# A change to a kernel

A Trainium2 kernel in raw Bass. Each change is traced through the code before it is run; then its result is given, and at the end why.

## The inputs

From the reference program:

~~~python
kernel_name = 'mk_early_fusion_d1_tok_img768_r4_623f56'
~~~

The reference program's inputs, by name, type and shape:

~~~text
x: float32 [32, 3, 112, 112]
txt: float32 [32, 32, 192]
L0_tok_pl_w: float32 [192, 3, 16, 16]
L0_tok_pl_b: float32 [192]
L0_tok_pl_dw: float32 [192, 1, 3, 3]
L0_tok_pl_pw: float32 [192, 192, 1, 1]
L0_tok_pl_pwb: float32 [192]
L0_tok_pg_w1: float32 [192, 768, 1, 1]
L0_tok_pg_b1: float32 [192]
L0_tok_pg_dw: float32 [192, 1, 3, 3]
L0_tok_pg_pw: float32 [192, 192, 1, 1]
L0_tok_pg_pwb: float32 [192]
L0_tok_pg_w2: float32 [192, 192, 1, 1]
L0_tok_pg_b2: float32 [192]
L0_tok_alpha: float32 [1, 192, 1, 1]
L0_tok_f1_dw: float32 [192, 1, 3, 3]
L0_tok_f1_pw: float32 [192, 192, 1, 1]
L0_tok_f1_pwb: float32 [192]
L0_tok_f2_dw: float32 [192, 1, 3, 3]
L0_tok_f2_pw: float32 [192, 192, 1, 1]
L0_tok_f2_pwb: float32 [192]
L0_tok_f3_dw: float32 [192, 1, 3, 3]
L0_tok_f3_pw: float32 [192, 192, 1, 1]
L0_tok_f3_pwb: float32 [192]
L0_tok_ln_g: float32 [192]
L0_tok_ln_b: float32 [192]
L0_tok_cls: float32 [1, 1, 192]
L0_attn_w_norm1: float32 [192]
L0_attn_W_in: float32 [384, 192]
L0_attn_W_gate: float32 [384, 192]
L0_attn_W_xproj: float32 [128, 384]
L0_attn_W_dt: float32 [384, 96]
L0_attn_b_dt: float32 [384]
L0_attn_A_log: float32 [384, 16]
L0_attn_D_skip: float32 [384]
L0_attn_W_out: float32 [192, 384]
L0_attn_w_ffn_norm: float32 [192]
L0_attn_W_up: float32 [512, 192]
L0_attn_W_gate_ffn: float32 [512, 192]
L0_attn_W_down: float32 [192, 512]
L0_ffn_ln1_g: float32 [192]
L0_ffn_ln1_b: float32 [192]
L0_ffn_in_proj_w: float32 [576, 192]
L0_ffn_in_proj_b: float32 [576]
L0_ffn_out_proj_w: float32 [192, 192]
L0_ffn_out_proj_b: float32 [192]
L0_ffn_ln2_g: float32 [192]
L0_ffn_ln2_b: float32 [192]
L0_ffn_router_w: float32 [8, 192]
L0_ffn_router_b: float32 [8]
L0_ffn_w1: float32 [8, 192, 768]
L0_ffn_b1: float32 [8, 768]
L0_ffn_w2: float32 [8, 768, 192]
L0_ffn_b2: float32 [8, 192]
~~~

## The kernel

This version passes the check below. Parts that the changes do not touch are left out, as marked.

~~~python
import itertools
from contextlib import ExitStack
import numpy as np
import concourse.bass as bass
from concourse import mybir
F32 = mybir.dt.float32
BF16 = mybir.dt.bfloat16
I32 = mybir.dt.int32
ALU = mybir.AluOpType
ACT = mybir.ActivationFunctionType
AX = mybir.AxisListType
B = 32
D = 192
HD = D // 2
# ... lines 15 to 17 left out
S = 1 + PATCHES + TXT
# ... lines 19 to 23 left out
    def __init__(self, eng, sem, base=0):
        self.eng, self.sem, self.base, self.n = eng, sem, base, 0
# ... lines 26 to 33 left out
def stack(base, *tensors):
    at = {}
    for name, size in tensors:
        at[name] = base
        base += -(-size // 32) * 32
    return at, base
# ... lines 40 to 55 left out
V_DSKIP = 111
# ... lines 57 to 61 left out
V_N = 125
CH = 4
# ... lines 64 to 76 left out
def tokenizer(nc, ctx, at, ps, H, vec, ident, eye, xcol, w_pl, w_pg, had, pw_mix, w96, vecs, pwb_row, lng_row, lnb_row, cls_row, txt):
    if True:
        def sb(name, shape, dt=F32):
            return nc.alloc_sbuf_tensor_at(name, shape, dt, offset=at[name])
        sems = []
        def sem(name):
            sems.append(ctx.enter_context(nc.semaphore(name)))
            return sems[-1]
# ... lines 85 to 102 left out
        TWO, PAIRS = ROW * GRID + PATCHES, IM // 2
        T0 = P1[0:TWO].rearrange("p k n -> p (k n)")[:, 0:CH * PAIRS * D].rearrange("p (b c) -> p b c", b=CH * PAIRS)
        rows = sb("rows", [TWO, 3, D])
# ... lines 106 to 296 left out
        def scalar(act, tail):
# ... lines 298 to 310 left out
            for k in range(2):
                own.did(act.activation(gate[:, 4 + k:5 + k], vec[0:HD, V_PG_B2 + k:V_PG_B2 + k + 1], ACT.Copy,
                                       scale=gate[:, k:k + 1]))
                n = own.did(act.activation(gate[:, 6 + k:7 + k], vec[0:HD, V_PL_PWB + k:V_PL_PWB + k + 1], ACT.Copy,
                                           scale=gate[:, 2 + k:3 + k]))
# ... lines 316 to 405 left out
        def vector(v, tail):
# ... lines 407 to 444 left out
            def third_sums(c):
                v.wait_ge(s_lr, c + 1)
# ... lines 447 to 473 left out
        def gpsimd(g, tail):
# ... lines 475 to 496 left out
            for w in range(WAVES):
# ... lines 498 to 512 left out
                if 0 <= w - 2 < CH:
# ... lines 514 to 518 left out
                    i.then_inc(s_lr, 1)
# ... lines 520 to 522 left out
        tok = Stage()
        tok.sync, tok.tensor, tok.scalar, tok.vector, tok.gpsimd, tok.sems = sync, tensor, scalar, vector, gpsimd, sems
        tok.s_out, tok.s_cls, tok.s_t0, tok.s_lr, tok.s_sum, tok.s_tapped, tok.s_dwf, tok.s_t1 = s_out, s_cls, s_t0, s_lr, s_sum, s_tapped, s_dwf, s_t1
        return tok
G = 4
N = G * S
ROUNDS = B // G
INNER = 384
NI = INNER // 128
STATE = 16
FFN = 512
NF = FFN // 128
EXPERTS = 8
TILES = B * S * 2 // 128 + EXPERTS - 1
RW = 208
# ... lines 538 to 542 left out
HEADS = 12
DH = 16
DFF = 768
KF = DFF // 128
U32 = mybir.dt.uint32
GROUPS = ((0, 8), (8, 28), (28, 32))
def attention_front(nc, ctx, at, ps, H, vec, ident, w_qk, w_v, w_ao, w_r, rows_c, cst):
    def sb(name, shape, dt=F32):
        return nc.alloc_sbuf_tensor_at(name, shape, dt, offset=at[name])
    def sem(name):
        return ctx.enter_context(nc.semaphore(name))
# ... lines 554 to 561 left out
    s_w = sem("c_w"); s_cst = sem("c_cst"); s_qb = sem("c_qb"); s_x2 = sem("c_x2s"); s_tr = sem("c_tr"); s_x2T = sem("c_x2T")
# ... lines 563 to 565 left out
    def loads(sp):
        for dst, src in ((wqk, w_qk), (wv, w_v), (wao, w_ao), (wr, w_r), (cs, cst)):
            sp.dma_start(dst[:], src).then_inc(s_w, 16)
        sp.dma_start(bro[:], rows_c.rearrange("(a n) -> a n", a=1).broadcast_to([S, 2 * D + EXPERTS])).then_inc(s_w, 16)
    def fills(g):
        g.memset(nh[:], -0.5).then_inc(s_nh, 1)
        g.memset(V[:], 1.0).then_inc(s_cst, 1)
        g.memset(kB[:], 0.0).then_inc(s_cst, 1)
        g.memset(XS[:], 0.0).then_inc(s_cst, 1)
        g.memset(inc[:], 0.0).then_inc(s_cst, 1)
# ... lines 576 to 611 left out
    def scale_bias(act):
        act.activation(qb[:], vec[:, V_QB:V_QB + 3], ACT.Copy, scale=0.25).then_inc(s_qb, 1)
        act.wait_ge(s_qb, 1)
    def keep_rows(act, j, place):
        for k in range(2):
            act.wait_ge(s_tr, j * 2 + (k + 1))
            act.activation(x2T[:, k, :], ps[0:HD, place(f"RT{k}"), 0:N], ACT.Identity, bias=vec[0:HD, V_LN1_B + k:V_LN1_B + k + 1],
                           scale=vec[0:HD, V_LN1_G + k:V_LN1_G + k + 1]).then_inc(s_x2T, 1)
    def keep_queries(act, j, par, place):
        for m_ in range(3):
            act.wait_ge(s_q, j * 3 + (m_ + 1))
            act.activation(qT[:, par, m_, :], ps[:, place(f"Q{m_}"), 0:N], ACT.Identity, bias=qb[:, m_:m_ + 1],
                           scale=0.25).then_inc(s_qT, 1)
# ... lines 625 to 642 left out
    fr.s_w, fr.s_cst, fr.s_x2, fr.s_tr, fr.s_x2T, fr.s_q, fr.s_k, fr.s_qT, fr.s_kT, fr.s_v, fr.s_V, fr.s_r1 = (
        s_w, s_cst, s_x2, s_tr, s_x2T, s_q, s_k, s_qT, s_kT, s_v, s_V, s_r1)
# ... lines 645 to 648 left out
def mamba(nc, ctx, block, at, ps, tok, fr, H, vec, ident, w_zg, w_x, w_dt, a_log, w_o, w_ug, w_dn, onehot, b_d, xs):
    if True:
        def sb(name, shape, dt=F32):
            return nc.alloc_sbuf_tensor_at(name, shape, dt, offset=at[name])
        def sem(name):
# ... lines 654 to 663 stand in the diff
        RING = 4
# ... lines 665 to 676 stand in the diff
        SIDE, SIDE0, BANK_A, BANK_C, BANK_Y = 2, 6, 0, 2, 4
        HALF = NI * N // 2
# ... lines 679 to 700 stand in the diff
        def bank(name):
            return SIDE0 + PLACE[name] % SIDE
        WIDE = {f"{w_}{m}": BANK_Y + (2 * m + k) % 4 for m in range(FFN // 128) for k, w_ in enumerate("GU")}
        WIDE.update(N0=BANK_Y, N1=BANK_Y + 1)
        def is_last(p):
            return isinstance(p, int) and p == ROUNDS - 1
        def wide(name, p):
            return WIDE[name] if is_last(p) else bank(name)
        def program(engine, scan_first, step, pre, post, ending, side_first=False, done=(), late=lambda: None):
# ... lines 710 to 734 left out
        def _(sp):
# ... lines 736 to 744 left out
            for j in range(ROUNDS):
                par = j % 2
                sp.wait_ge(s_Bs, j + 1)
                if j >= 2:
                    sp.wait_ge(s_bx, (j - 1) * STATE)
                sp.dma_start(b_d[par], Bs[:]).then_inc(s_bd, 16)
                sp.wait_ge(s_bd, 16 * (j + 1))
                for g in range(STATE // GROUP):
                    rows = slice(g * GROUP, (g + 1) * GROUP)
                    sp.dma_start(Bb[:, par, rows, :],
                                 b_d[par, rows, :].rearrange("(a s) n -> a s n", a=1).broadcast_to([128, GROUP, N])).then_inc(s_Bb[g], 16)
                if j == 0:
                    sp.wait_ge(tok.s_out[CH - 1], 32)
# ... lines 758 to 760 left out
                    for s_ in tok.sems:
                        sp.sem_clear(s_)
                part = BUCKET_ROWS // ROUNDS
                sp.dma_start(xs[j * part:(j + 1) * part, :].rearrange("(n p) c -> p n c", p=128),
                             zero[:].rearrange("p (a c) -> p a c", a=1).broadcast_to([128, part // 128, RW])).then_inc(s_zf, 16)
            sp.wait_ge(s_dt, ROUNDS)
            sp.wait_ge(s_P3, ROUNDS)
# ... lines 768 to 772 left out
        def _(pe):
            def free(name, mine, other):
                n = PLACE[name]
                side = SIDE_TILES[n][1]
                for back in range(1, len(SIDE_TILES) // SIDE + 1):
# ... lines 778 to 784 stand in the diff
                    if not isinstance(index, int) or index >= 0:
                        pe.wait_ge(s_free, index * per + at)
                    return
            def turn(src, names, done, mine, other):
                for k in range(2):
                    free(names[k], mine, other)
# ... lines 791 to 800 left out
            def step_size(name, m, j, other):
                free(name, j, other)
                pe.matmul(ps[:, bank(name), 0:N], wdt[:, m * 128:(m + 1) * 128], dtin[:], start=True, stop=True).then_inc(s_dtp, 1)
            def pre(j, par, s, other):
                if s == 2:
                    pe.wait_ge(s_hn, j + 1)
                    turn(hn, ("RT0", "RT1"), s_tr, j, other)
                if s in (3, 4, 5):
                    m = s - 3
                    if m == 0:
                        pe.wait_ge(s_cst, 1)
                        pe.wait_ge(s_hT, j * 2 + 2)
                    free(f"RI{m}", j, other)
# ... lines 814 to 825 stand in the diff
                    step_size("D1", 1, j, other)
                if s == 9:
                    step_size("D2", 2, j, other)
            def post(p, par, s, other):
                if s == 1:
                    pe.wait_ge(s_y, p + 1)
                    for h in range(2):
                        free(f"O{h}", p, other)
                        for q in range(2):
                            c = (2 * h + q) * S
                            for k in range(NI):
                                mm = pe.matmul(ps[0:S, bank(f"O{h}"), q * D:(q + 1) * D], y[:, k * N + c:k * N + c + S], wo[:, k, :],
                                               start=k == 0, stop=k == NI - 1)
# ... lines 839 to 851 stand in the diff
                if s == 14:
                    pe.wait_ge(s_av, p * 4 + 4)
                    for h in range(2):
                        if not is_last(p):
                            free(f"N{h}", p, other)
# ... lines 857 to 862 left out
            def spread_c(i, par, t):
                at_least(pe, s_hc, i * STATE + t - 1)
                if t % STATE == 0:
                    pe.wait_ge(s_P3, i + t // STATE + 1)
                pe.matmul(ps[:, BANK_C + t % 2, 0:N], sel[:, t % STATE, :], P3[:, (par + t // STATE) % 2, :],
                          start=True, stop=True).then_inc(s_pc, 1)
            def first():
                pe.wait_ge(tok.s_t0, CH * IM // 4)
                pe.sem_inc(s_left, 1)
# ... lines 872 to 881 stand in the diff
                mm.then_inc(s_ys, 1)
# ... lines 883 to 889 stand in the diff
            EARLY = (2, 3, 4)
            def tail(point):
                for s in {"first gates": (2, 3), "second gates": (4,)}[point]:
# ... lines 893 to 920 left out
        def _(act):
            def keep_turned(dst, names, v_, done, kept, j):
                high = slice(64, 128)
                act.wait_ge(done, j * 2 + 1)
                act.activation(dst[:, 0, :], ps[:, bank(names[0]), 0:N], ACT.Identity, bias=0.0, scale=vec[:, v_:v_ + 1]).then_inc(kept, 1)
# ... lines 926 to 932 left out
            def softplus_in(j, m):
                if isinstance(j, int) and j == 0 and m == 0:
                    act.wait_ge(s_cst, 2)
# ... lines 936 to 944 stand in the diff
            def pre(j, par, s, other):
                if s == 0:
                    if isinstance(j, int) and j == 0:
                        act.wait_ge(s_r1, 1)
                    for q in range(G):
                        h_, b = rows_of(j, q)
                        a = act.activation(hn[:, q, :], h_, ACT.Identity, bias=nb12[:, b], scale=r12[:, b])
                    a.then_inc(s_hn, 1)
                if s == 2:
                    keep_turned(hT, ("RT0", "RT1"), V_H_NORM, s_tr, s_hT, j)
# ... lines 955 to 972 stand in the diff
                if s == 9:
                    softplus_in(j, 2)
                    act.wait_ge(s_xd, j * 3 + 3)
                    act.activation(f2(u[:]), f2(ax[:]), ACT.Exp, scale=-1.0).then_inc(s_u, 1)
                if s == 11 and other is None:
                    logarithm(j)
                if s == 14:
                    if other is not None:
                        act.wait_ge(s_x1, other * 2 + 2)
                    for q in range(G):
                        h_, b = rows_of(j, q)
                        act.activation(xl[:, par, q, :], h_, ACT.Identity, bias=nb1[:, b], scale=r1[:, b]).then_inc(s_xl, 1)
            def post(p, par, s, other):
                if s in (3, 4):
# ... lines 987 to 990 left out
                    if h == 1:
                        act.wait_ge(s_sq, p * G + G)
                        act.activation(ms[:], ss[:], ACT.Copy, bias=1e-6, scale=1.0 / D).then_inc(s_ms, 1)
                if s == 5:
                    act.wait_ge(s_rr, p + 1)
                    for q in range(G):
# ... lines 997 to 1004 stand in the diff
                    if m == 1 and other is not None:
                        logarithm(other)
                    act.wait_ge(s_g, p * 4 + (m + 1))
                    act.activation(th[:, m % 2, :], ps[:, wide(f"G{m}", p), 0:N], ACT.Tanh, scale=0.5).then_inc(s_th, 1)
            def decays(i, par, t):
                for h, parts in ((0, ((0, 0, G, 0), (1, 0, G // 2, N))), (1, ((1, G // 2, G, 0), (2, 0, G, N // 2)))):
                    at_least(act, s_scan, 2 * (i * STATE + t) + (h - 1))
# ... lines 1012 to 1018 left out
                    a.then_inc(s_ab, 1)
            def first():
                act.sem_inc(s_left, 1)
                act.wait_ge(s_A2, 1)
                act.activation(f2(A[:]), f2(A[:]), ACT.Exp).then_inc(s_A, 1)
                act.wait_ge(s_A, 1)
                act.activation(f2(A[:]), f2(A[:]), ACT.Copy, scale=-1.0).then_inc(s_A, 1)
                act.wait_ge(s_A, 2)
# ... lines 1027 to 1041 stand in the diff
                fr.scale_bias(act)
                fr.keep_rows(act, 0, fr.place)
                post(last, 1, 7, None)
                post(last, 1, 10, None)
                post(last, 1, 11, None)
                act.wait_ge(fr.s_cst, 4)
# ... lines 1048 to 1056 left out
        def _(v):
# ... lines 1058 to 1060 left out
            def chunk_stats(c):
                a = slice(c * IM, (c + 1) * IM)
                v.wait_ge(tok.s_out[c], 32)
# ... lines 1064 to 1072 left out
                own.need(own.n)
                v.sem_inc(s_var, 1)
            def pre(j, par, s, other):
                if s in (3, 4, 5):
# ... lines 1077 to 1088 stand in the diff
                    v.wait_ge(s_w1, 1)
                    v.tensor_tensor(f2(ax[:]), f2(u[:]), f2(ax[:]), ALU.subtract).then_inc(s_sp, 1)
                    v.wait_ge(s_sp, 1)
                    v.tensor_tensor(f2(ax[:]), f2(ax[:]), f2(rl[:]), ALU.add).then_inc(s_sp, 1)
                    v.wait_ge(s_sp, 2)
                    v.wait_ge(s_c1, 1)
                    v.wait_ge(tok.s_sum, 8 * 2 * CH)
# ... lines 1096 to 1107 stand in the diff
                    for h in range(2):
                        v.wait_ge(s_o, p * 2 + (h + 1))
                        v.tensor_tensor(x1[:, 2 * h:2 * h + 2, :], xl[:, par, 2 * h:2 * h + 2, :],
                                        ps[0:S, bank(f"O{h}"), 0:2 * D].rearrange("p (j c) -> p j c", j=2), ALU.add).then_inc(s_x1, 1)
                if s in (10, 11, 12, 13):
# ... lines 1113 to 1117 left out
                    v.scalar_tensor_tensor(av[:, m, :], th[:, m % 2, :], 0.5, ps[:, wide(f"U{m}", p), 0:N], ALU.mult, ALU.mult).then_inc(s_av, 1)
# ... lines 1119 to 1125 left out
            def scan(i, t):
                for h in range(2):
                    v.wait_ge(s_ab, 2 * (i * STATE + t) + (h + 1))
                    if h == 0:
                        v.wait_ge(s_bx, i * STATE + (t + 1))
                        at_least(v, s_ys, i * STATE + (t - LONG + 1))
                    c = slice(h * HALF, (h + 1) * HALF)
                    v.tensor_tensor_scan(f2(hs[:, t % LONG])[:, c], ps[:, BANK_A + h, 0:HALF], f2(Bx[:, t % RING])[:, c],
                                         0.0, ALU.mult, ALU.add).then_inc(s_scan, 1)
            def first():
                v.sem_inc(s_left, 1)
                scan(0, 0)
            def step(i, par, s, last):
                v.wait_ge(s_scan, 2 * (i * STATE + s) + 2)
                v.wait_ge(s_pc, i * STATE + (s + 1))
# ... lines 1141 to 1148 stand in the diff
                if point == "last but one taps":
                    v.wait_ge(tok.s_cls, 32)
                    chunk_stats(0)
# ... lines 1152 to 1158 stand in the diff
                if point == "last taps":
# ... lines 1160 to 1165 stand in the diff
            v.sem_inc(s_H, 2)
            pre(0, 0, 6, None)
            v.wait_ge(s_wA, 16)
            v.tensor_scalar(f2(A[:]), f2(A[:]), 80.0, None, ALU.min).then_inc(s_A2, 1)
# ... lines 1170 to 1176 stand in the diff
                post(last, 1, 1, None)
                v.wait_ge(fr.s_r1, 1)
                fr.rows_in(v, 0)
                v.wait_ge(s_H, 2 * ROUNDS)
# ... lines 1181 to 1192 left out
                v.wait_ge(fr.s_cst, 4)
# ... lines 1194 to 1196 left out
        def _(g):
            def chunk_roots(c):
                a = slice(c * IM, (c + 1) * IM)
                g.wait_ge(s_var, c + 1)
                g.tensor_tensor(root[:, :, a], root[:, :, a], nh[:], ALU.pow).then_inc(s_root, 1)
                g.wait_ge(s_root, c + 1)
                g.tensor_tensor(nb[:, :, a], root[:, :, a], negm[:, a].rearrange("p (a b) -> p a b", a=1).broadcast_to([S, 2, IM]),
                                ALU.mult).then_inc(s_r1, 1)
# ... lines 1205 to 1211 stand in the diff
                    g.tensor_scalar(f2(ax[:]), f2(u[:]), 1.0, -1.0, ALU.add, ALU.add).then_inc(s_w1, 1)
                    g.wait_ge(s_w1, j + 1)
                    g.tensor_tensor(f2(ax[:]), f2(u[:]), f2(ax[:]), ALU.subtract).then_inc(s_sp, 1)
                    g.wait_ge(s_sp, j * 2 + 1)
                    g.tensor_tensor(f2(ax[:]), f2(ax[:]), f2(rl[:]), ALU.add).then_inc(s_sp, 1)
                if s == 11:
                    g.wait_ge(s_c1, j + 1)
                    g.wait_ge(s_sp, j * 2 + 2)
                    g.tensor_tensor(f2(dt[:, par]), f2(ax[:]), f2(lnw[:]), ALU.add).then_inc(s_dt, 1)
# ... lines 1221 to 1232 left out
            def inputs(i, par, t):
# ... lines 1234 to 1239 left out
                g.tensor_tensor(Bx[:, t % RING], dtz[:, p],
                                Bb[:, p, t % STATE, :].rearrange("p (a n) -> p a n", a=1).broadcast_to([128, NI, N]),
                                ALU.mult).then_inc(s_bx, 1)
            def first():
                g.wait_ge(tok.s_tapped, CH)
                g.wait_ge(tok.s_dwf[2], CH)
# ... lines 1246 to 1261 left out
            def ending(last):
                g.wait_ge(s_bx, ROUNDS * STATE)
# ... lines 1264 to 1274 left out
FIRST = 12
FULL_ROUNDS = 4
assert (FULL_ROUNDS * G * S * 2 - EXPERTS * 127) // 128 >= FIRST
def attention(nc, ctx, block, at, ps, fr, left, H, out, xs, W1, W2, te, to, ident, vec, w1d, w2d, b2d):
    if True:
        def sb(name, shape, dt=F32):
            return nc.alloc_sbuf_tensor_at(name, shape, dt, offset=at[name])
        def sem(name):
            return ctx.enter_context(nc.semaphore(name))
        mv, r1, r12, nh, wqk, wv, wao, wr, bro, cs = fr.mv, fr.r1, fr.r12, fr.nh, fr.wqk, fr.wv, fr.wao, fr.wr, fr.bro, fr.cs
        kB, V, XS, inc, turned, x2, x2T, qT = fr.kB, fr.V, fr.XS, fr.inc, fr.turned, fr.x2, fr.x2T, fr.qT
        s_w, s_cst, s_x2, s_tr, s_x2T, s_q, s_k, s_qT, s_kT, s_v, s_V, s_r1 = (
# ... lines 1287 to 1305 left out
        s_PTv = sem("c_PTv"); s_av = sem("c_av"); s_rc = sem("c_rc"); s_ao = sem("c_ao"); s_at = sem("c_at"); s_aoT = sem("c_aoT"); s_op = sem("c_op")
# ... lines 1307 to 1322 left out
        def bank(name):
            return SIDE0 + PLACE[name] % 2
# ... lines 1325 to 1335 left out
        def program(engine, step, front, norm=lambda p, par, q: None, route=lambda i, par, q: None):
# ... lines 1337 to 1346 left out
        def _(sp):
# ... lines 1348 to 1358 left out
            sp.dma_start(ex.b2[:], b2d.rearrange("(a e) d -> a e d", a=1).broadcast_to([128, EXPERTS, D])).then_inc(s_b2, 16)
# ... lines 1360 to 1377 left out
        def _(pe):
            pe.wait_ge(s_cst, 4)
# ... lines 1380 to 1382 left out
            def free(name, i):
                n = PLACE[name]
                for k in range(n - 2, n - 2 - len(SIDE_TILES), -2):
                    _, off, s_free, per, at = SIDE_TILES[k]
                    r = i + off if k >= 0 else i - 1 + off
                    if is_round(r):
                        pe.wait_ge(s_free, r * per + at)
                        return
# ... lines 1391 to 1526 left out
        def _(act):
# ... lines 1528 to 1535 left out
            def route(i, par, q):
                if q == 0 and is_round(i - 2):
                    for k in range(2):
                        act.wait_ge(s_nt, (i - 2) * 2 + (k + 1))
                        act.activation(xnT[:, k, :], ps[0:HD, bank(f"NT{k}"), 0:N], ACT.Identity,
                                       bias=vec[0:HD, V_LN2_B + k:V_LN2_B + k + 1],
                                       scale=vec[0:HD, V_LN2_G + k:V_LN2_G + k + 1]).then_inc(s_xnT, 1)
# ... lines 1543 to 1870 left out
def experts(nc, ctx, at, ps, out, W1, W2, te, to, ident, vec, xs, s_s, s_tab, s_b2):
    if True:
        def sb(name, shape, dt=F32):
            return nc.alloc_sbuf_tensor_at(name, shape, dt, offset=at[name])
        def sem(name):
            return ctx.enter_context(nc.semaphore(name))
        xg = sb("xg", [128, 2, RW]); xT = sb("xT", [HD + 1, 2, 2, 128]); hb = sb("hb", [128, 2, DFF])
        hT = sb("hT_", [128, 2, KF, 128]); yb = sb("yb", [128, 2, D]); yt = sb("yt", [128, 4, D]); b2 = sb("b2", [128, EXPERTS, D])
# ... lines 1879 to 1881 left out
        s_cst = sem("e_cst"); s_tx = sem("e_tx"); s_xT = sem("e_xT"); s_h = sem("e_h"); s_ge = sem("e_ge"); s_cp = sem("e_cp")
# ... lines 1883 to 1917 left out
        def tensor(pe):
# ... lines 1919 to 1929 left out
            def up(j, p, e):
                pe.wait_ge(s_xT, j + 1)
                if isinstance(j, int) and j == 0:
                    pe.wait_ge(s_cst, 1)
# ... lines 1934 to 1947 left out
            def down(j, p, e, between):
# ... lines 1949 to 1955 left out
                mm.then_inc(s_y, 1)
# ... lines 1957 to 1994 left out
        def vector(v):
            t = Stage()
            def ones():
                v.memset(xT[HD:HD + 1], 1.0).then_inc(s_cst, 1)
# ... lines 1999 to 2004 left out
            def step(j, p4):
                p = p4 % 2
                e_out = expert(j - 1) if is_tile(j - 1) else None
                if is_tile(j):
                    v.wait_ge(s_ht, j + 1)
                    v.tensor_copy(hT[:, p].rearrange("p (a k) n -> p a (k n)", a=2), ps[:, FLIPPED:FLIPPED + 2, 0:384]).then_inc(s_hT, 1)
# ... lines 2011 to 2014 left out
                if is_tile(j - 1):
                    n = (p4 + 3) % 4
                    v.wait_ge(s_y, j)
# ... lines 2018 to 2055 left out
def _paired(first, second):
    import numpy as np
    first, second = np.asarray(first).T, np.asarray(second).T
# ... lines 2059 to 2079 left out
def _layout(x):
# ... lines 2081 to 2097 left out
    cols += [thirds(t["attn_b_dt"]), thirds(t["attn_D_skip"]), thirds(_heads(bq)), thirds(_heads(bk)), np.arange(128, dtype=f32)[:, None]]
    cols += [_two_thirds(t["attn_w_norm1"]), _two_thirds(t["attn_w_ffn_norm"])]
    a["vecs"] = np.concatenate(cols, axis=1)
    a["pwb_row"], a["lng_row"], a["lnb_row"] = t["tok_f3_pwb"], t["tok_ln_g"], t["tok_ln_b"]
    a["cls_row"] = np.broadcast_to(t["tok_cls"].reshape(1, 192), (32, 192))
    a["txt"] = t["txt"]
# ... lines 2104 to 2116 stand in the diff
    a["w_v"], a["w_ao"], a["w_r"] = rows(wv, 96), rows(t["ffn_out_proj_w"], 96), rows(t["ffn_router_w"], 96)
    a["rows_c"] = np.concatenate([bv, t["ffn_out_proj_b"], t["ffn_router_b"]])
    w1 = np.zeros((97, 2, 8, 768), f32)
    w1[0:96] = t["ffn_w1"].reshape(8, 2, 96, 768).transpose(2, 1, 0, 3)
# ... lines 2121 to 2125 left out
    before = np.triu(np.ones((s, s), f32), 1)
# ... lines 2127 to 2133 left out
def places(base):
    F, NS = 4, 3 * N * 4
    shared, base = stack(-(-base // 32) * 32, ("vec", V_N * F), ("b_id", 128 * F), ("te", (TILES + 1) * F),
                         ("to", (TILES + 1) * F))
    pad, half = PADN * F, NP * 2 * F
    dense = 2 * IM * ROW * GRID * F
    early, over = stack(base, ("wp", 6 * D * F), ("hd", 2 * PIX * F), ("wc", KT * 2 * D * F), ("pwm", 3 * D * F), ("xc", 2 * KT * NP * F),
                        ("D1", 3 * NP * F), ("LS", half), ("G2", half), ("TG", half), ("PF0", 2 * pad), ("PF1", 2 * pad))
# ... lines 2142 to 2149 stand in the diff
    assert early["xc"] <= first["diag"] and first["diag"] + 9 * HD * F <= first["wzg"] and first["wzg"] <= early["D1"]
    assert top <= late["L2"] and first["Bb"] < early["PF0"]
    scan, top = stack(top, ("Bx", 4 * NS))
    assert top <= late["L2"]
    more, top = stack(late["L2"], ("z", 2 * NS), ("P3", 2 * N * 2), ("Pm", N * 2), ("A", NI * STATE * F), ("wo", NI * D * F), ("wdn", NF * D * F))
    assert top <= late["prod"]
    rest, top = stack(late["prod"], ("dt", 2 * NS), ("dtz", 2 * NS), ("xl", 2 * G * D * F))
    assert top <= late["DF0"]
    states, top = stack(top, ("hs", 4 * NS))
    assert top <= late["rows"]
    post, top = stack(top, ("y", NS), ("x1", G * D * F), ("hf", G * D * F), ("hfT", 2 * N * F), ("th", 2 * N * F), ("av", NF * N * F),
# ... lines 2161 to 2166 left out
    front, top = stack(base, ("wqk", 12 * 128 * F), ("wv", 2 * D * F), ("wao", 2 * D * F), ("wr", 2 * EXPERTS * F),
# ... lines 2168 to 2171 left out
    routing, top = stack(top, ("c_x", 2 * D * F), ("ao", 2 * D * F), ("aoT", 4 * S * F), ("XN", 2 * G * D * F),
# ... lines 2173 to 2177 left out
    top = max(top, first["Bb"])
    heads, top = stack(top, ("c_inc", EXPERTS * (G + 1) * F), ("kB", 24 * N * F), ("XS", 2 * G * RW * F))
    assert top <= scan["Bx"]
    heads2, top = stack(top, ("E", 2 * HEADS * S * F), ("PT", 2 * HEADS * S * F))
    w_experts, end = stack(top, ("W1", 2 * EXPERTS * DFF * F), ("W2", KF * EXPERTS * D * F))
    tiles, top = stack(heads["kB"], ("xg", 2 * RW * F), ("xT", 4 * 128 * F), ("yb", 2 * D * F), ("yt", 4 * D * F), ("b2", EXPERTS * D * F),
                       ("tail", 4 * (EXPERTS + 1) * F), ("dest", 4 * F))
    assert top <= heads["kB"] + 12 * N * F
    tiles2, top = stack(heads["kB"] + 12 * N * F, ("hb", 2 * DFF * F), ("hT_", 2 * KF * 128 * F), ("XS2", G * RW * F))
    assert top <= heads["XS"]
    table_, top = stack(front["wqk"], ("XS3", G * RW * F), ("c_le2", (TILES + 1 - FIRST) * EXPERTS * F))
    assert top <= front["wv"]
    table1, top = stack(front["c_stats"], ("c_le1", FIRST * EXPERTS * F), ("c_fl", EXPERTS * F), ("c_t1", EXPERTS * F))
# ... lines 2191 to 2195 left out
def program(nc, io):
    xs = nc.dram_tensor("buckets", (BUCKET_ROWS, RW), F32, kind="Internal").ap()
    b_d = nc.dram_tensor("b_rows", (2, STATE, N), F32, kind="Internal").ap()
    with nc.sbuf_tensor("H", [S, B, D], F32) as H:
        with ExitStack() as ctx, ExitStack() as tok_ctx:
            ps = ctx.enter_context(nc.psum_tensor("ps", [128, 8, BANK], F32))
            at = places(nc.sbuf_base)
            vec = nc.alloc_sbuf_tensor_at("vec", [128, V_N], F32, offset=at["vec"])
            ident = nc.alloc_sbuf_tensor_at("b_id", [128, 128], F32, offset=at["b_id"])
            tok = tokenizer(nc, tok_ctx, at, ps, H, vec, ident, io["eye"], io["xcol"], io["w_pl"], io["w_pg"], io["had"], io["pw_mix"],
# ... lines 2206 to 2216 left out
def kernel(**inputs):
# ... lines 2218 to 2221 left out
    io = {name: nc.dram_tensor(f"in_{name}", a.shape, mybir.dt.from_np(a.dtype), kind="ExternalInput").ap()
          for name, a in arrays.items()}
    io["out"] = nc.dram_tensor("out_0", (128 + B * S, D), F32, kind="ExternalOutput").ap()
# ... lines 2225 to 2227 left out
~~~

## The check

Each version is built for the chip and then run in the instruction-level simulator with its race detector on. The run must end, and the outputs must be finite and agree with the reference within bounds. A version can fail by a data race, a semaphore race, a deadlock, NaN or inf, wrong values, a read of memory that it has not written, or a refusal by the build. The simulator fills memory that was never written with NaN and refuses most reads of bytes that still belong to an earlier tile.

## Change 1, to the kernel above

~~~diff
--- before.py
+++ after.py
@@ -654,10 +654,10 @@
             return ctx.enter_context(nc.semaphore(name))
         mv = sb("b_mv", [S, B, 2]); root = sb("b_root", [S, 2, B]); nb = sb("b_nb", [S, 2, B]); negm = sb("b_negm", [S, B])
         st = sb("b_st", [S, IM, 6]); r1, r12, nb1, nb12 = root[:, 0, :], root[:, 1, :], nb[:, 0, :], nb[:, 1, :]
-        wzg = sb("wzg", [128, 3, INNER]); wx = sb("wx", [128, NI, 192]); wdt = sb("wdt", [HD, INNER])
+        wzg = sb("wzg", [128, 3, INNER]); wx = sb("wx", [128, NI, 128]); wdt = sb("wdt", [HD, INNER])
         wo = sb("wo", [128, NI, D]); wug = sb("wug", [128, 3, FFN]); wdn = sb("wdn", [128, NF, D])
         A = sb("A", [128, NI, STATE])
-        oh = sb("oh", [HD, 2 * STATE]); sel = sb("sel", [HD, STATE, 128], BF16)
+        oh = sb("oh", [128, 2 * STATE]); sel = sb("sel", [128, STATE, 128], BF16)
         zero = sb("b_zero", [128, RW])
         s_w = sem("b_w"); s_wA = sem("b_wA"); s_wo = sem("b_wo"); s_wug = sem("b_wug"); s_cst = sem("b_cst"); s_zero = sem("b_zs"); s_zf = sem("b_zf")
         s_own = sem("b_own"); s_left = sem("b_left"); s_var = sem("b_var"); s_root = sem("b_roots"); s_nh = sem("b_nhs"); nh = sb("b_nh", [S, 2, IM])
@@ -665,12 +665,12 @@
         LONG = 4
         AHEAD = 3
         xl = sb("xl", [S, 2, G, D]); hn = sb("hn", [S, G, D]); hT = sb("hT", [128, 2, N])
-        sg = sb("sg", [128, NI, N]); z = sb("z", [128, 2, NI * N]); dtin = sb("dtin", [HD, N])
-        P3 = sb("P3", [HD, 2, N], BF16); Pm = sb("Pm", [32, N], BF16); R = sb("R", [64, N]); Bs = sb("Bs", [STATE, N])
+        sg = sb("sg", [128, 2, N]); z = sb("z", [128, 2, NI * N]); dtin = sb("dtin", [HD, N])
+        P3 = sb("P3", [128, 2, N], BF16); Pm = sb("Pm", [32, N], BF16); R = sb("R", [32, N]); Bs = sb("Bs", [STATE, N])
         rl = sb("rl", [128, NI, N]); ax = sb("ax", [128, NI, N]); u = sb("u", [128, NI, N]); lnw = sb("lnw", [128, NI, N])
         dt = sb("dt", [128, 2, NI, N]); dtz = sb("dtz", [128, 2, NI, N])
         Bb = sb("Bb", [128, 2, STATE, N]); Bx = sb("Bx", [128, RING, NI, N])
-        hs = sb("hs", [128, LONG, NI, N])
+        hs = sb("hs", [128, LONG, NI, N]); skip = sb("skip", [128, NI, 128])
         y = sb("y", [128, NI * N]); x1 = sb("x1", [S, G, D]); hf = sb("hf", [S, G, D]); hfT = sb("hfT", [128, 2, N])
         th = sb("th", [128, 2, N]); av = sb("av", [128, NF, N])
         ss = sb("b_ss", [S, G]); ms = sb("b_ms", [S, G]); rr = sb("b_rr", [S, G])
@@ -679,22 +679,22 @@
         GROUP = 4
         s_A = sem("b_A"); s_A2 = sem("b_A2"); s_r1 = sem("b_r1s")
         s_hn = sem("b_hn"); s_tr = sem("b_tr"); s_hT = sem("b_hT"); s_gt = sem("b_gt"); s_zi = sem("b_zi")
-        s_sg = sem("b_sg"); s_z = sem("b_z"); s_xp = [sem("b_xp0"), sem("b_xp1")]; s_dtin = sem("b_dtin"); s_hi = sem("b_hi")
+        s_sg = sem("b_sg"); s_z = sem("b_z"); s_xp = sem("b_xp"); s_dtin = sem("b_dtin"); s_hi = sem("b_hi")
         s_Bs = sem("b_Bs"); s_bd = sem("b_bd"); s_Bb = [sem(f"b_Bb{g}") for g in range(STATE // GROUP)]
         s_R = sem("b_Rs"); s_mid = sem("b_mid"); s_P3 = sem("b_P3"); s_dtp = sem("b_dtp"); s_xd = sem("b_xd"); s_u = sem("b_u")
         s_w1 = sem("b_w1"); s_c1 = sem("b_c1"); s_sp = sem("b_sp"); s_dt = sem("b_dt"); s_dtz = sem("b_dtz"); s_pc = sem("b_pc")
-        s_ab = sem("b_ab"); s_bx = sem("b_bx"); s_scan = sem("b_scan"); s_hc = sem("b_hc"); s_ys = sem("b_ys"); s_y = sem("b_y")
+        s_ab = sem("b_ab"); s_bx = sem("b_bx"); s_scan = sem("b_scan"); s_hc = sem("b_hc"); s_ys = sem("b_ys"); s_skip = sem("b_skip"); s_y = sem("b_y")
         s_o = sem("b_o"); s_x1 = sem("b_x1"); s_sq = sem("b_sqs"); s_ms = sem("b_mss"); s_rr = sem("b_rr2"); s_hf = sem("b_hf"); s_tr2 = sem("b_tr2")
         s_hfT = sem("b_hfT"); s_g = sem("b_g"); s_up = sem("b_up"); s_th = sem("b_th"); s_tv = sem("b_tv"); s_av = sem("b_av"); s_dn = sem("b_dn")
         s_H = sem("b_H"); s_xl = sem("b_xl"); s_add = sem("b_add")
+        PIECES = ((0, 0, 0, N), (0, 1, N, HALF), (1, 1, HALF, 2 * N), (1, 2, 2 * N, 3 * N))
         def f2(t):
             return t.rearrange("p a b -> p (a b)")
-        NONE = (None, 2, None, 0, 0)
         SIDE_TILES = [("O0", 0, s_x1, 2, 1), ("O1", 0, s_x1, 2, 2), ("RT0", 1, s_hT, 2, 1), ("RT1", 1, s_hT, 2, 2),
                       ("RG0", 1, s_z, 3, 1), ("RI0", 1, s_z, 3, 1), ("RG1", 1, s_z, 3, 2), ("RI1", 1, s_z, 3, 2),
-                      ("RG2", 1, s_z, 3, 3), ("RI2", 1, s_z, 3, 3), ("X1", 1, s_R, 1, 1), ("X0", 1, s_dtin, 1, 1),
+                      ("RG2", 1, s_z, 3, 3), ("RI2", 1, s_z, 3, 3), ("X", 1, s_R, 1, 1),
                       ("PT0", 0, s_hfT, 2, 1), ("PT1", 0, s_hfT, 2, 2), ("D0", 1, s_xd, 3, 1), ("D1", 1, s_xd, 3, 2),
-                      ("D2", 1, s_xd, 3, 3), NONE, ("G0", 0, s_av, 4, 1), ("U0", 0, s_av, 4, 1),
+                      ("D2", 1, s_xd, 3, 3), ("G0", 0, s_av, 4, 1), ("U0", 0, s_av, 4, 1),
                       ("G1", 0, s_av, 4, 2), ("U1", 0, s_av, 4, 2), ("G2", 0, s_av, 4, 3), ("U2", 0, s_av, 4, 3),
                       ("G3", 0, s_av, 4, 4), ("U3", 0, s_av, 4, 4), ("N0", 0, s_H, 2, 3), ("N1", 0, s_H, 2, 4)]
         PLACE = {t[0]: n for n, t in enumerate(SIDE_TILES)}
@@ -778,7 +778,7 @@
                     k = n - SIDE * back
                     _, kind, s_free, per, at = SIDE_TILES[k]
                     index = mine if kind == side else other
-                    if kind == 2 or index is None:
+                    if index is None:
                         continue
                     if k < 0:
                         index = index - 1
@@ -814,12 +814,11 @@
                     pair((bank(f"RG{m}"), bank(f"RI{m}")), wzg, hT, m, (s_gt, s_zi))
                 if s == 6:
                     pe.wait_ge(s_z, j * 3 + 3)
-                    for n in (1, 0):
-                        free(f"X{n}", j, other)
-                        for k in range(NI):
-                            mm = pe.matmul(ps[0:HD, bank(f"X{n}"), 0:N], wx[:, k, n * 96:(n + 1) * 96], z[:, par, k * N:(k + 1) * N],
-                                           start=k == 0, stop=k == NI - 1)
-                        mm.then_inc(s_xp[n], 1)
+                    free("X", j, other)
+                    for k in range(NI):
+                        mm = pe.matmul(ps[:, bank("X"), 0:N], wx[:, k, :], z[:, par, k * N:(k + 1) * N],
+                                       start=k == 0, stop=k == NI - 1)
+                    mm.then_inc(s_xp, 1)
                 if s == 8:
                     pe.wait_ge(s_dtin, j + 1)
                     step_size("D0", 0, j, other)
@@ -839,13 +838,15 @@
                         mm.then_inc(s_o, 1)
                 if s == 7:
                     pe.wait_ge(s_hf, p + 1)
+                    if other is not None:
+                        pe.wait_ge(s_dtin, other + 1)
                     turn(hf, ("PT0", "PT1"), s_tr2, p, other)
                 if s in (10, 11, 12, 13):
                     m = s - 10
                     if m == 0:
                         pe.wait_ge(s_hfT, p * 2 + 2)
                     if not is_last(p):
-                        free(f"G{m}", p, other)
+                        free(f"U{m}", p, other)
                     elif m >= 2:
                         pe.wait_ge(s_av, p * 4 + (m - 1))
                     pair((wide(f"G{m}", p), wide(f"U{m}", p)), wug, hfT, m, (s_g, s_up))
@@ -872,10 +873,15 @@
                 pe.wait_ge(s_cst, 3)
                 spread_c(0, 0, 0)
                 spread_c(0, 0, 1)
-            def add_y(i, s):
+            def add_y(i, par, s):
                 pe.wait_ge(s_hc, i * STATE + (s + 1))
                 if s == 0:
                     at_least(pe, s_y, i)
+                if s == STATE - 1:
+                    if isinstance(i, int) and i == 0:
+                        pe.wait_ge(s_skip, 1)
+                    for h, m, a, b in PIECES:
+                        pe.matmul(ps[:, BANK_Y + h, a - h * HALF:b - h * HALF], skip[:, m, :], z[:, par, a:b], start=False, stop=False)
                 for h in range(2):
                     mm = pe.matmul(ps[:, BANK_Y + h, 0:HALF], ident[:], f2(hs[:, s % LONG])[:, h * HALF:(h + 1) * HALF],
                                    start=s == 0, stop=s == STATE - 1)
@@ -883,7 +889,7 @@
             def step(i, par, s, last):
                 if not last or s + 2 < STATE:
                     spread_c(i, par, s + 2)
-                add_y(i, s)
+                add_y(i, par, s)
             def late():
                 pe.wait_ge(s_wo, 32)
                 pe.wait_ge(s_wug, 16)
@@ -936,9 +942,6 @@
                 act.wait_ge(s_dtp, j * 3 + (m + 1))
                 act.activation(rl[:, m, :], ps[:, bank(f"D{m}"), 0:N], ACT.Relu, bias=vec[:, V_B_DT + m:V_B_DT + m + 1])
                 act.activation(ax[:, m, :], ps[:, bank(f"D{m}"), 0:N], ACT.Abs, bias=vec[:, V_B_DT + m:V_B_DT + m + 1]).then_inc(s_xd, 1)
-            def step_in(j):
-                act.wait_ge(s_xp[0], j + 1)
-                act.activation(dtin[:], ps[0:HD, bank("X0"), 0:N], ACT.Copy).then_inc(s_dtin, 1)
             def logarithm(j):
                 act.wait_ge(s_u, j + 1)
                 act.activation(f2(lnw[:]), f2(u[:]), ACT.Ln, bias=1.0).then_inc(s_c1, 1)
@@ -955,18 +958,19 @@
                 if s in (3, 4, 5):
                     m = s - 3
                     act.wait_ge(s_gt, j * 3 + (m + 1))
-                    act.activation(sg[:, m, :], ps[:, bank(f"RG{m}"), 0:N], ACT.Tanh, scale=0.5).then_inc(s_sg, 1)
+                    if m == 2:
+                        act.wait_ge(s_z, j * 3 + 1)
+                    act.activation(sg[:, m % 2, :], ps[:, bank(f"RG{m}"), 0:N], ACT.Tanh, scale=0.5).then_inc(s_sg, 1)
                 if s == 6:
-                    act.wait_ge(s_xp[1], j + 1)
+                    act.wait_ge(s_xp, j + 1)
                     at_least(act, s_bd, j * 16)
-                    act.activation(Bs[:], ps[0:STATE, bank("X1"), 0:N], ACT.Copy).then_inc(s_Bs, 1)
-                    act.activation(P3[:, par, :], ps[0:HD, bank("X1"), 0:N], ACT.Copy).then_inc(s_hi, 1)
+                    act.activation(Bs[:], ps[96:96 + STATE, bank("X"), 0:N], ACT.Copy).then_inc(s_Bs, 1)
+                    act.activation(P3[96:128, par, :], ps[96:128, bank("X"), 0:N], ACT.Copy).then_inc(s_hi, 1)
+                    act.activation(dtin[:], ps[0:HD, bank("X"), 0:N], ACT.Copy).then_inc(s_dtin, 1)
                 if s == 7:
-                    if other is None:
-                        step_in(j)
                     act.wait_ge(s_R, j + 1)
-                    act.activation(P3[32:64, par, :], R[32:64, :], ACT.Copy)
-                    act.activation(Pm[:], R[0:32, :], ACT.Copy).then_inc(s_mid, 1)
+                    act.activation(P3[32:64, par, :], R[:], ACT.Copy)
+                    act.activation(Pm[:], R[:], ACT.Copy).then_inc(s_mid, 1)
                 if s == 8:
                     softplus_in(j, 0)
                     softplus_in(j, 1)
@@ -997,8 +1001,6 @@
                         a = act.activation(hf[:, q, :], x1[:, q, :], ACT.Copy, scale=rr[:, q:q + 1])
                     a.then_inc(s_hf, 1)
                 if s == 7:
-                    if other is not None:
-                        step_in(other)
                     keep_turned(hfT, ("PT0", "PT1"), V_HF_NORM, s_tr2, s_hfT, p)
                 if s in (10, 11, 12, 13):
                     m = s - 10
@@ -1027,15 +1029,26 @@
                 act.wait_ge(s_cst, 3)
                 decays(0, 0, 0)
                 decays(0, 0, 1)
+            def drain(p):
+                act.wait_ge(s_ys, p * STATE + STATE)
+                act.activation(y[:].rearrange("p (a n) -> p a n", a=2), ps[:, BANK_Y:BANK_Y + 2, 0:HALF], ACT.Copy).then_inc(s_y, 1)
             def step(i, par, s, last):
+                if s == 0 and (not isinstance(i, int) or i > 0):
+                    drain(i - 1)
                 if not last or s + 2 < STATE:
                     decays(i, par, s + 2)
+                if s == 3 and isinstance(i, int) and i == 0:
+                    act.wait_ge(s_bx, 1)
+                    for m in range(NI):
+                        a = act.activation(skip[:, m, :], ident[:], ACT.Copy, scale=vec[:, V_DSKIP + m:V_DSKIP + m + 1])
+                    a.then_inc(s_skip, 1)
             def late():
                 act.wait_ge(s_r1, CH)
             def tail(point):
                 for s in {"first gates": (0, 2, 3), "second gates": (4,)}[point]:
                     pre(0, 0, s, None)
             def ending(last):
+                drain(last)
                 post(last, 1, 3, None)
                 post(last, 1, 4, None)
                 post(last, 1, 5, None)
@@ -1077,12 +1090,11 @@
                     m = s - 3
                     v.wait_ge(s_sg, j * 3 + (m + 1))
                     v.wait_ge(s_zi, j * 3 + (m + 1))
-                    v.scalar_tensor_tensor(z[:, par, m * N:(m + 1) * N], sg[:, m, :], 1.0, ps[:, bank(f"RI{m}"), 0:N],
+                    v.scalar_tensor_tensor(z[:, par, m * N:(m + 1) * N], sg[:, m % 2, :], 1.0, ps[:, bank(f"RI{m}"), 0:N],
                                            ALU.add, ALU.mult).then_inc(s_z, 1)
                 if s == 6:
-                    x_ = ps[:, bank("X1"), 0:N]
                     v.wait_ge(s_hi, j + 1)
-                    v.tensor_tensor(R[:], x_[0:64], P3[0:64, par, :], ALU.subtract).then_inc(s_R, 1)
+                    v.tensor_tensor(R[:], ps[96:128, bank("X"), 0:N], P3[96:128, par, :], ALU.subtract).then_inc(s_R, 1)
                 if s == 10 and isinstance(j, int) and j == 0:
                     v.wait_ge(s_u, 1)
                     v.tensor_scalar(f2(ax[:]), f2(u[:]), 1.0, -1.0, ALU.add, ALU.add).then_inc(s_w1, 1)
@@ -1096,12 +1108,6 @@
                     v.tensor_tensor(f2(dt[:, par]), f2(ax[:]), f2(lnw[:]), ALU.add).then_inc(s_dt, 1)
                     v.wait_ge(s_dt, 1)
                     v.tensor_tensor(f2(dtz[:, par]), f2(dt[:, par]), z[:, par, :], ALU.mult).then_inc(s_dtz, 1)
-            def drain(p, par):
-                v.wait_ge(s_ys, p * STATE + STATE)
-                for h, m, a, b in ((0, 0, 0, N), (0, 1, N, HALF), (1, 1, HALF, 2 * N), (1, 2, 2 * N, 3 * N)):
-                    n = v.scalar_tensor_tensor(y[:, a:b], z[:, par, a:b], vec[:, V_DSKIP + m:V_DSKIP + m + 1],
-                                               ps[:, BANK_Y + h, a - h * HALF:b - h * HALF], ALU.mult, ALU.add)
-                n.then_inc(s_y, 1)
             def post(p, par, s, other):
                 if s == 1:
                     v.wait_ge(s_xl, (p + 1) * G)
@@ -1141,8 +1147,6 @@
                 v.tensor_tensor(hs[:, s % LONG], hs[:, s % LONG],
                                 ps[:, BANK_C + s % 2, 0:N].rearrange("p (a n) -> p a n", a=1).broadcast_to([128, NI, N]),
                                 ALU.mult).then_inc(s_hc, 1)
-                if s == 0 and (not isinstance(i, int) or i > 0):
-                    drain(i - 1, 1 - par)
                 if not last or s + 1 < STATE:
                     scan(i, s + 1)
             def tail(point):
@@ -1152,7 +1156,7 @@
                     v.wait_ge(s_w, 64)
                     v.tensor_scalar(wzg[:, 1, :], wzg[:, 1, :], 0.5, None, ALU.mult)
                     v.tensor_scalar(wzg[64:128, 2, :], wzg[64:128, 2, :], 0.5, None, ALU.mult).then_inc(s_cst, 1)
-                    v.tensor_copy(sel[:], oh[:, STATE:2 * STATE].rearrange("p (s a) -> p s a", a=1).broadcast_to([HD, STATE, 128])).then_inc(s_cst, 1)
+                    v.tensor_copy(sel[:], oh[:, STATE:2 * STATE].rearrange("p (s a) -> p s a", a=1).broadcast_to([128, STATE, 128])).then_inc(s_cst, 1)
                 if point == "last wave":
                     v.wait_ge(tok.s_lr, CH - 1)
                     pre(0, 0, 3, None)
@@ -1160,6 +1164,8 @@
                     pre(0, 0, 4, None)
                 if point == "last rows":
                     v.wait_ge(tok.s_t0, CH * IM // 4)
+                    v.wait_ge(tok.s_lr, CH)
+                    v.memset(P3[64:96], 0.0)
                     v.memset(ps[:, BANK_A:BANK_A + 2, :], 0.0).then_inc(s_cst, 1)
                     pre(0, 0, 5, None)
             tok.vector(v, tail)
@@ -1170,7 +1176,6 @@
             for c in range(1, CH):
                 chunk_stats(c)
             def ending(last):
-                drain(last, 1)
                 post(last - 1, 0, 14, None)
                 post(last - 1, 0, 15, None)
                 fr.stats(v, own, 0)
@@ -1205,7 +1210,7 @@
             def pre(j, par, s, other):
                 if s == 7:
                     g.wait_ge(s_mid, j + 1)
-                    g.tensor_tensor(P3[0:32, par, :], R[0:32, :], Pm[:], ALU.subtract).then_inc(s_P3, 1)
+                    g.tensor_tensor(P3[0:32, par, :], R[:], Pm[:], ALU.subtract).then_inc(s_P3, 1)
                 if s in (10, 11) and isinstance(j, int) and j == 0:
                     return
                 if s == 10:
@@ -2104,13 +2109,13 @@
     rows = lambda w, p: w.T.reshape(-1, p, w.shape[0]).transpose(1, 0, 2)
     a["w_zg"] = _paired(t["attn_W_gate"], t["attn_W_in"])
     wx = t["attn_W_xproj"]
-    a["w_x"] = rows(np.concatenate([wx[0:96]] + [wx[96:128]] * 3), 128)
+    a["w_x"] = rows(wx, 128)
     a["w_dt"] = t["attn_W_dt"].T
     a["a_log"] = t["attn_A_log"].reshape(3, 128, 16).transpose(1, 0, 2)
     a["w_o"] = rows(t["attn_W_out"], 128)
     a["w_ug"] = _paired(t["attn_W_gate_ffn"], t["attn_W_up"])
     a["w_dn"] = rows(t["attn_W_down"], 128)
-    a["onehot"] = np.tile(np.eye(32, dtype=f32), (3, 1))
+    a["onehot"] = np.eye(32, dtype=f32)[np.arange(128) % 32] * (np.arange(128) // 32 != 2).astype(f32)[:, None]
     a["eye"] = np.eye(128, dtype=f32)
     wq, wk, wv = t["ffn_in_proj_w"].reshape(3, 192, 192)
     a["w_qk"] = rows(np.concatenate([_heads(wq), _heads(wk)]), 96).reshape(96, 2, 6, 128)
@@ -2142,8 +2147,8 @@
     late, end = stack(over, ("PF2", 2 * pad), ("L2", CH * half), ("R2", half), ("prod", PRODUCTS * NP * F), ("DF0", dense),
                       ("DF1", dense), ("DF2", dense), ("wf", 8 * D * F), ("rows", 3 * D * F), ("gate", 8 * F), ("st", IM * 6 * F),
                       ("mv", B * 2 * F), ("ve", B * F), ("rs", B * F), ("nh", B * F), ("P1", 3 * pad))
-    first, top = stack(base, ("rl", NS), ("ax", NS), ("u", NS), ("lnw", NS), ("hn", G * D * F), ("hT", 2 * N * F), ("sg", NS),
-                       ("dtin", N * F), ("R", N * F), ("Bs", N * F), ("wzg", 4 * INNER * F), ("wx", NI * 192 * F), ("wdt", INNER * F),
+    first, top = stack(base, ("rl", NS), ("ax", NS), ("u", NS), ("lnw", NS), ("hn", G * D * F), ("hT", 2 * N * F), ("sg", 2 * N * F), ("skip", NI * 128 * F),
+                       ("dtin", N * F), ("R", N * F), ("Bs", N * F), ("wzg", 4 * INNER * F), ("wx", NI * 128 * F + 544), ("wdt", INNER * F),
                        ("sel", STATE * 128 * 2), ("Bb", 2 * STATE * N * F))
     first["oh"] = first["rl"]
     first["diag"] = -(-first["dtin"] // 64) * 64
~~~

### Trace

1. The hunks, in order.
- Tiles: `wx` 192 to 128 columns; `oh`, `sel`, `P3` 96 to 128 partitions; `R` 64 to 32; `sg` three slots to two; `skip` is new.
- Semaphores: `s_xp` becomes one; `s_skip` is new. `PIECES` is added.
- `SIDE_TILES`: `X1`, `X0` and `NONE` become one `X`; banks 6 and 7.
- `free` drops the kind-2 test.
- PE: one x-projection into `X`; a wait on `s_dtin` before the PT turn; `free(U{m})` replaces `free(G{m})`; skip matmuls into banks 4 and 5.
- ACT: `step_in` goes, `dtin` is copied at s 6, `drain` moves here, `skip` is built.
- DVE: `R` from rows 96:128, `drain` removed, `P3[64:96]` memset.
- GpSimd: `R[:]`. Host: `w_x`, `onehot`. Layout: `sg`, `skip`, `wx`.

2. Layout. `diag` needs 9*96*4 = 3456 bytes below `wzg`, and `dtin`, `R`, `Bs` supply about 12N, so N is at least near 288. N must also be a multiple of 4 with 3N/2 at most 512. For N = 324 (S = 81), `sg` falls from 3904 to 2592 bytes (-1312), `skip` adds 1536, and `wx` goes from 2304 to 2080 (-224). The sum is 0, so `wdt`, `sel` and `Bb` stay put while `dtin` through `wzg` move up 224. The 544 pad looks sized for that. `diag` also moves up, so `early["xc"] <= first["diag"]` still holds. The slack of `wzg <= early["D1"]` depends on lines left out. `wx` data needs 1536 of its 2080 bytes.

3. Projection rows. `W_xproj` has rows 0:96 for dt, 96:112 for B and 112:128 for C, so `rows(wx, 128)` is [128, 3, 128] and matches the tile. X holds dt in 0:96, B in 96:112, C in 112:128. `Bs[:]` reads 96:112. `sel` takes columns 16:32 of `oh`; partition 112+s has index 16+s, partition 48+s likewise (middle part), 16+s (low part). Partitions 64:96 are zeroed by `!= 2`. P3 has high in 96:128, middle in 32:64, low in 0:32. The sum equals C as before.

4. Does the 128-row contraction read unwritten P3? A zero weight times NaN would be NaN. `v.memset(P3[64:96], 0.0)` covers both `par` slots and precedes, on the same engine, the PSUM memset that increments `s_cst`. PE's `first` waits `s_cst` 3 before `spread_c`. Rows 0:32 are gated by `s_P3`, which follows `s_mid`, which follows the in-order ACT writes. Every row is written.

5. Does that memset land on live tokenizer data? P3 sits in `L2` at +7776. The added `v.wait_ge(tok.s_lr, CH)` waits for GpSimd's last increment, which also orders `third_sums`. Can the wait hang? It stands after the `s_t0` wait for all rows. What GpSimd waits on before its fourth increment is left out, so only a small doubt stays.

6. X bank sharing. ACT increments `s_hi` and then reads `ps[0:HD, bank("X")]` for `dtin`; DVE, released by `s_hi`, reads `ps[96:128]` of the same bank at the same time. Is this a collision? ACT covers quadrants 0 to 2 and DVE quadrant 3; the Trainium skill's PSUM page states that different quadrants of one bank may be accessed together and measured them clean. The earlier ACT reads of rows 96:128 end before `s_hi` fires.

7. Places: O 0,1; RT 2,3; RG/RI 4 to 9; X 10; PT 11,12; D 13 to 15; G/U 16 to 23; N 24,25. That is 26 entries, even, so wraparound keeps the bank. X waits for RG2 through `s_z`. PT1 (12) finds X and waits only `s_R`, which leaves out the `dtin` read; the new `pe.wait_ge(s_dtin, other + 1)` closes that. D1 (14) without a post finds X as well, and s 8 already waits `s_dtin`. D2 finds D0.

8. G0 is in bank 6 after D1, U0 in bank 7 after D2. `free("U0")` waits `s_xd` 3*other+3, which is later than D1's +2. For p = 6 with `other` None it falls back to PT0, and `s_hfT` p*2+2 covers PT1. U1 waits `s_av` 1, which also follows G0's tanh. At round 1, RT0 with no post goes back to D1 at index 0: `s_xd` 2. O0 for p = 0 waits on `s_H` 1, which `v.sem_inc(s_H, 2)` already meets, but `s_y` 1 now comes from ACT, behind ACT's own reads of D1 and D2.

9. `sg` with two slots. m = 2 overwrites slot 0; `act.wait_ge(s_z, j * 3 + 1)` waits for DVE's read. m = 0 of the next round follows PE's `s_z` j*3+3 wait through `s_gt`. In round 0 DVE's `pre(0,0,3)` needs of ACT only its s 3, issued before s 5, so no cycle appears.

10. Skip matmuls. With HALF = 486 the pieces are 0:324, 324:486 in bank 4 and 486:648, 648:972 in bank 5. They come after `start=True` at s 0 has written the full width and before the last ident matmul, all with start False, so they add. D_skip times z per channel is diag(D) @ z, as `skip` is the scaled identity. PE waited for `s_z` before X. Every operand is fp32.

11. z reuse. Round j's z overwrites the slot of j-2 at s 3 of scan j-1. DVE has then seen `s_pc` for (j-1, 3), whose matmul PE issued at step 1, after `add_y(j-2, ..., 15)`. Matmuls complete in program order per the Trainium skill's TensorE page, so the read is over.

12. Drain on ACT. At step 0 of round i it waits `s_ys` 16i. ACT issued decays (i,0) and (i,1) before that, and `s_ys` 16i needs only scans of round i-1. PE's `add_y(i,0)` waits `s_y` i, later. No cycle. y itself: the O matmuls of p = i-2 precede `s_ys` 16i on PE. The [128,2,486] read against the flat `y` keeps the order. The last drain precedes `post(last,...)`, and PE's O matmuls wait `s_y` 8.

13. `skip` lifetime. The writes wait `s_bx` 1, behind GpSimd's `first`, which waits for the tokenizer's taps; ACT increments `s_skip` on the third copy. The read lasts to step 15 of round 7. For N = 324, `skip` is at base+23872 to 25408, formerly within `sg` and `dtin`, whose use ended earlier. Do front buffers overlay it early? `wqk`, `wv`, `wao`, `wr` end near base+9280. ACT's front writes follow `drain(last)`. GpSimd's `V` fill could come before PE's last skip read. Its offset stands in omitted lines. This is a possible race that the printed lines do not show.

14. GpSimd's `tensor_tensor` takes `R[:]`, `Pm[:]` at partitions 0:32, all in SBUF. R's DVE inputs are one PSUM and one SBUF operand, so neither the two-PSUM rule nor the two-SBUF quadrant rule applies. ACT outputs begin at quadrant boundaries.

15. Weighing: no certain fault is found. The riskiest visible access is the `dtin` read of bank X beside DVE's read, closed by separate quadrants and by the `s_dtin` wait before PT1. The residual danger is a data race of `skip` with an attention-front buffer, then the hidden `wzg` bound. The forecast is a pass.

Verdict before the run: it passes the check (chance of passing: 75 in 100).

### Result

The version passed the check.

## Why change 1 passed

A near version failed with a data race:

~~~text
PsumBankConflict: PSUM bank conflict (core 0): DVE READ(ps) and the earlier Activation READ(ps) both use PSUM bank 6, partitions 96-127, and nothing orders them: the earlier instruction is Activation instruction #171 and engine DVE is only synchronized with Activation instructions through #170.
Prior Instruction I-1899 : ACT Activation out=[dt.float32@Bs_123_set:[[328, 16], [1, 328]]] in=[dt.float32@ps_set+396288:[[4096, 16], [1, 328]], 0, 1, 0] func=ActivationFunctionType.Copy  update:S[b_Bs]++1
[cut]
~~~

From that version to this one:

~~~diff
--- before.py
+++ after.py
@@ -964,7 +964,7 @@
                 if s == 6:
                     act.wait_ge(s_xp, j + 1)
-                    act.activation(P3[96:128, par, :], ps[96:128, bank("X"), 0:N], ACT.Copy).then_inc(s_hi, 1)
                     at_least(act, s_bd, j * 16)
                     act.activation(Bs[:], ps[96:96 + STATE, bank("X"), 0:N], ACT.Copy).then_inc(s_Bs, 1)
+                    act.activation(P3[96:128, par, :], ps[96:128, bank("X"), 0:N], ACT.Copy).then_inc(s_hi, 1)
                     act.activation(dtin[:], ps[0:HD, bank("X"), 0:N], ACT.Copy).then_inc(s_dtin, 1)
                 if s == 7:
~~~

The x-projection now lands in one PSUM tile, `bank("X")`, in bank 6. ACT reads it for `Bs`, `P3` and `dtin`, and DVE reads `ps[96:128, bank("X"), 0:N]` for `R`. DVE waits only on `v.wait_ge(s_hi, j + 1)`.

The passing order puts `Bs` first and lets the `P3` copy of rows 96:128 carry `.then_inc(s_hi, 1)`. ACT is a strict FIFO engine, so `s_hi` then covers both ACT reads of quadrant 96-127. The `dtin` copy comes after it but reads only `ps[0:HD, ...]`, which lies in the other three quadrants.

The near version issues the `P3` copy, and so the increment, before `Bs`. Its message names the `Bs` copy as Activation instruction #171 with DVE synchronized only through #170; #170 is likely the `P3` copy, and the DVE read is likely the `R` subtract. Both reads use bank 6, partitions 96-127.

The deciding rule is that two engines may not touch one bank and quadrant unordered, reads included. The message shows it, and the Trainium skill's PSUM page measured read-with-read collisions giving error 1004 and mostly wrong data. The near version on a chip: not run.

The trace in hindsight. The forecast was right. Step 6 decided it: the earlier ACT reads "end before `s_hi` fires", and `dtin` stays in other quadrants.

The message prints N = 328, so these are false:
- Step 2, "N = 324 (S = 81)" and "3904 to 2592": S is 82, and `sg` falls from 3936 to 2624. The changes -1312, +1536 and -224 still sum to 0.
- Step 5, "+7776": +7872.
- Step 10, "HALF = 486", "0:324", "324:486", "486:648", "648:972": 492, 0:328, 328:492, 492:656, 656:984.
- Step 12, "[128,2,486]": 492.
- Step 13, "base+23872 to 25408": 24064 to 25600.

Steps 2, 5 and 13 rested partly on left-out lines. The run settles for the checker the `wzg` bound, the `s_lr` wait and the possible `skip` race.

To carry over. When several PSUM tiles are merged into one bank read by two engines, check that the semaphore releasing the second engine is incremented by the last of the first engine's reads in the shared 32-partition quadrant, or by a later compute instruction of that engine. Reads against reads count, and reads left after the increment must stay in other quadrants or be ordered after the second engine's read.
